# A change to a kernel

A Trainium2 kernel in raw Bass. Each change is traced through the code before it is run; then its result is given, and at the end why.

## The inputs

The reference program's inputs, by name, type and shape:

~~~text
x: float32 [100000, 96]
src: int32 [50000]
dst: int32 [50000]
edge_attr_96: float32 [50000, 96]
L0_gnn_W0: float32 [96, 96]
L0_gnn_b0: float32 [96]
L0_gnn_g0: float32 [96]
L0_gnn_be0: float32 [96]
L0_gnn_W1: float32 [96, 96]
L0_gnn_b1: float32 [96]
L0_gnn_g1: float32 [96]
L0_gnn_be1: float32 [96]
L1_gnn_W1: float32 [96, 96]
L1_gnn_b1: float32 [96]
L1_gnn_W2: float32 [96, 96]
L1_gnn_b2: float32 [96]
~~~

## The kernel

This version passes the check below. Parts that the changes do not touch are left out, as marked.

~~~python
import math
from collections import deque
from contextlib import ExitStack
import concourse.bass as bass
from concourse import mybir
class Item:
    def __init__(self, at, per, c, total):
        self.at, self.per, self.c, self.total = at, per, c, total
        self.index = c if at is None else at * per + c
    def of(self, ring, passes=0):
        slot = self.c % ring
        n = self.c // ring + passes * len(range(slot, self.total, ring))
# ... lines 13 to 17 left out
def run_steps(eng, per_turn, stages):
# ... lines 19 to 37 left out
    while t < end:
# ... lines 39 to 41 left out
        if stretch >= 3 and t > 0:
            with eng.Fori(t, t + stretch) as at:
# ... lines 44 to 154 left out
def gnn_kernel(nc, x, src, dst, edge_attr, w0, b0, g0, be0, w1, b1, g1, be1, mw1, mb1, mw2, mb2, out):
# ... lines 156 to 161 left out
    N, D = x.shape
    E = src.shape[0]
    P, S = 128, 8
    BLOCK = P * S
    BLOCKS = -(-N // BLOCK)
# ... lines 167 to 173 left out
    WIDE = D + 1
# ... lines 175 to 185 left out
    X_RING, Y_RING, HOTS, QUADS, ATTRS, ROWS_P = 10, 10, 6, 12, 5, 3
# ... lines 187 to 207 left out
    table0, table1, table2 = (nc.dram_tensor(n, (PADDED, w), fp32, kind="Internal").ap()
# ... lines 209 to 215 left out
        return v.rearrange("(a d) -> a d", a=1)
    def block_parts(it):
        return TAIL_P if it.last() else P
    def edge_parts(it):
        return TAIL_E if it.last() else P
    def groups(lag, stage):
        return (lag, stage, 4, GROUPS, 0, GROUPS)
    def behind(r, lead):
        z = lead + 4
        def at_step(d, k):
            return max(0, k - z - d)
        def blocks(d, stage, lo=0, hi=BLOCKS):
            return [(z + d, stage, 4, BLOCKS, lo, hi)]
        def halves(d, stage):
            return [(2 * z + d, stage, 8, 2 * BLOCKS, 0, 2 * BLOCKS)]
        return blocks, halves, at_step
    def first_blocks(lag, stage):
        return (lag, stage, 8, BLOCKS, 0, BLOCKS)
    def half(it):
        h, n = it.of(2)
        return it.c // 2 % 2, h, n
    def four_back(it):
        return it.at is not None or it.c >= 4
    ctx, held = ExitStack(), []
    with ctx:
        held.append(ctx)
        def sb(name, shape, dt=fp32):
            return held[-1].enter_context(nc.sbuf_tensor(name, shape, dt))
        def sbs(name, n, shape, dt=fp32):
            return [sb(f"{name}{i}_", shape, dt) for i in range(n)]
        def sem(name):
            return held[-1].enter_context(nc.semaphore(name))
        def sems(name, n):
            return [sem(f"{name}{i}") for i in range(n)]
        in_band = sb("in_band", [1, 1], i32)
        ps = [ctx.enter_context(nc.psum_tensor(f"ps{i}", [P, 2, 512], fp32)) for i in range(4)]
        ps_turn, ps_sum, ps_out = ps[0], ps[1], (ps[2], ps[3])
        lin_in, fast_weights, dst_in, src_in = sem("lin_in"), sem("fast_weights"), sem("dst_in"), sem("src_in")
        pool_set, pe_part, counted, deg_summed = sem("pool_set"), sem("pe_part"), sem("counted"), sem("deg_summed")
# ... lines 255 to 262 stand in the diff
        TURNED_EDGES, DEG_COUNTED, RANKED, TURNED_W1, TURNED_DST, TURNED_SRC, FITS_SUMMED = range(1, 8)
        fast = ExitStack()
        with fast:
            held.append(fast)
            ident_f = sb("ident_f", [P, P])
            node_at = sb("node_at", [P, S, P])
            w0a_f, mw2a_f = sb("w0a_f", [D + 1, D]), sb("mw2a_f", [D + 1, D])
            w1a_f, w1s_f = sb("w1a_f", [D + 3, D]), sb("w1s_f", [D, D])
            turn_w1 = sb("turn_w1", [D, 2])
            g0c_f, mw1s_f, mb1s_f = sb("g0c_f", [D, 1]), sb("mw1s_f", [D, D]), sb("mb1s_f", [D, 1])
            gain1_f, shift1_f = sb("gain1_f", [P, D]), sb("shift1_f", [P, D])
            dst_of, src_of = sb("dst_of", [P, SLOTS]), sb("src_of", [P, SLOTS], i32)
            ds2 = sb("ds2", [P, COLS, 2])
            starts = sb("starts", [1, SUPERS], i32)
            x_f = sbs("x_f", X_RING, [P, S, D])
            stat_a, stat_b = sbs("stat_a", 2, [P, COLS4, 3]), sbs("stat_b", 2, [P, COLS4, 3])
            scale_a, shift_a, var_a, rstd_a, var_c = (
                sbs(n, 2, [P, COLS4]) for n in ("scale_a", "shift_a", "var_a", "rstd_a", "var_c"))
            square_f, gap_f = (sb(n, [P, COLS4]) for n in ("square_f", "gap_f"))
            power_f = sbs("power_f", 3, [P, COLS4], i32)
            y_f = sbs("y_f", Y_RING, [P, S, D])
            rows_f = sbs("rows_f", 3, [P, 4 * S * (D + 3)])
            early = ExitStack()
            with early:
                held.append(early)
                ones = sb("ones", [P, P])
                edge_rows, edge_rowsf = sb("edge_rows", [P, 4, P], i32), sb("edge_rowsf", [P, 4, P])
                base_node = sb("base_node", [P, TILES])
                e_part, e_high, e_low, e_rel = (
                    sb(n, [P, TILES], i32) for n in ("e_part", "e_high", "e_low", "e_rel"))
                part_h, col_h = sb("part_h", [P, TILES], fp16), sb("col_h", [P, TILES], fp16)
                count_p, count_c = sb("count_p", [P, P, CHUNK], fp16), sb("count_c", [P, HOT_COLS, CHUNK], fp16)
                hot_p = sbs("hot_p", 2, [P, CHUNK * P], fp16)
                hot_c = sbs("hot_c", 2, [P, CHUNK * HOT_COLS], fp16)
                zeros_b = sb("zeros_b", [P, HALF], fp16)
                deg_f, root_f, recip_f, sq_f = (sb(n, [P, COLS]) for n in ("deg_f", "root_f", "recip_f", "sq_f"))
                cuts, counts = sb("cuts", [P, SUPERS]), sb("counts", [P, SUPERS])
                signs, deg_copy = sbs("signs", 2, [P, 4 * P]), sb("deg_copy", [P, COLS])
                bound, rank_f = sb("bound", [1, SUPERS]), sb("rank_f", [1, SUPERS])
# ... lines 302 to 313 left out
            x0_f = x_f + y_f
# ... lines 315 to 318 left out
            self_done, summed_f, skip_done, messages, out_done, quad_split, high_done = (
                sem(n) for n in ("self_done", "summed_f", "skip_done", "messages", "out_done",
                                 "quad_split", "high_done"))
            kept = sems("kept", X_RING)
            x_shifted, gained_f = sem("x_shifted"), sem("gained_f")
            pair_done, hot_ready_f, evicted, projected, tanh_done, normed_f = (
                sem(n) for n in ("pair_done", "hot_ready_f", "evicted", "projected", "tanh_done", "normed_f"))
            h_done, edges_relu, hide_mm, hidden_done, hidden_ones, out_mm = (
                sem(n) for n in ("h_done", "edges_relu", "hide_mm", "hidden_done", "hidden_ones", "out_mm"))
            held.pop()
        general = ExitStack()
        with general:
# ... lines 331 to 359 left out
            before = sb("before", [P, U, GROUP], bf16)
# ... lines 361 to 368 left out
            got = sbs("got", 4, [P, U, WIDE])
            attr = sbs("attr", 2, [P, U, D])
            message = sbs("message", 2, [P, U, D])
            summed = sbs("summed", 2, [P, U, WIDE])
            x_in = sbs("x_in", 4, [P, S, D])
            a_in = sbs("a_in", 2, [P, S * WIDE])
            scaled = sbs("scaled", 2, [P, S * WIDE])
            turned = sbs("turned", 2, [D + 2, BLOCK])
            hidden = sbs("hidden", 2, [D + 1, BLOCK])
            tanhs = sbs("tanhs", 4, [P, S, D])
            normed = sbs("normed", 2, [P, S, D])
            gained = sbs("gained", 2, [P, S, D])
            shifted = sbs("shifted", 2, [P, S, D])
            x1 = sbs("x1", 4, [P, S, D])
            x_ring = x_in + x1
            h_out = sbs("h_out", 4, [P, S * WIDE])
            x_plus_h = sbs("x_plus_h", 2, [P, S, D])
            stats = sbs("stats", 4, [P, S, 6])
            mean2, mdiff, m2sum, mdiff2, var, rstd, ln_a, ln_b = (
                sbs(n, 4, [P, S]) for n in ("mean2", "mdiff", "m2sum", "mdiff2", "var", "rstd", "ln_a", "ln_b"))
            stats_b = sbs("stats_b", 4, [P, S, 6])
            mean2_b, mdiff_b, m2sum_b, mdiff2_b, var_b, rstd_b, ln_b_b = (
                sbs(n + "_b", 4, [P, S]) for n in ("mean2", "mdiff", "m2sum", "mdiff2", "var", "rstd", "ln_b"))
            edges_in, EDGES_IN_0 = lin_in, 16 * 3
            weights_in, WEIGHTS_IN_0 = fast_weights, 16 * 12
            spare_zeroed, SPARE_ZEROED_0 = dst_in, 16 * SUPERS
            consts_ready, CONSTS_READY_0 = deg_summed, 1
            fill, FILL_0 = counted, SUPERS
            ones_ready, ONES_READY_0 = root_known, 2
            index_ready, INDEX_READY_0 = chunk_ready, len(CHUNKS)
            index_step, INDEX_STEP_0 = applied, BLOCKS
            tail_clear, TAIL_CLEAR_0 = chunk_used, len(CHUNKS)
            w1_ready, W1_READY_0 = src_in, 16 * SUPERS
            be0_w1, BE0_W1_0 = pe_part, FITS_SUMMED
            hot_ready = sems("hot_ready", 2)
            hot_part_ready = sems("hot_part_ready", 2)
            part_taken = sems("part_taken", 2)
            hot_used = sems("hot_used", 2)
            deg_ready, DEG_READY_0 = pool_set, SET_BANDS
# ... lines 408 to 415 stand in the diff
            d_ab = sem("d_ab")
            c_tanh, c_var, c_rstd, c_ab, c_applied, c_column, c_stored = (
                sems(n, 4) for n in ("c_tanh", "c_var", "c_rstd", "c_ab", "c_applied", "c_column", "c_stored"))
            p0_x = sems("p0_x", 8)
            d_shifted, d_gained, d_summed, d_skip, d_skip_stored = (
                sems(n, 2) for n in ("d_shifted", "d_gained", "d_summed", "d_skip", "d_skip_stored"))
            d_x, d_var, d_rstd, d_relu = (sems(n, 4) for n in ("d_x", "d_var", "d_rstd", "d_relu"))
            m_stored = sems("m_stored", 4)
            m_turned, m_evicted, m_mm1, m_hidden, m_mm2, m_out = (
                sems(n, 2) for n in ("m_turned", "m_evicted", "m_mm1", "m_hidden", "m_mm2", "m_out"))
            e_row, e_same, e_rows, e_step, e_mm, e_summed, e_added, e_attr, e_sum, e_msg = (
                sems(n, 2) for n in ("e_row", "e_same", "e_rows", "e_step", "e_mm", "e_summed", "e_added", "e_attr",
                                     "e_sum", "e_msg"))
            e_src, e_got = sems("e_src", 4), sems("e_got", 4)
            held.pop()
        def all_done(eng, ring_sems, total, passes, value):
            for j, s in enumerate(ring_sems):
                eng.wait_ge(s, value * passes * len(range(j, total, len(ring_sems))))
        def block_cols(i):
            return slice(i * S, (i + 1) * S)
        def slabs(t, w):
            return t[:, 0:S * w].rearrange("p (s d) -> p s d", s=S)
        def row_slabs(i, w):
            k = i % 4 * S * w
            return rows_f[i // 4 % 3][:, k:k + S * w].rearrange("p (s d) -> p s d", s=S)
        def batch_rows(n, w):
            return rows_f[n % 3][:, 0:4 * S * w].rearrange("p (c d) -> p c d", d=w)
        def batch_cols(n):
            return min(4, BLOCKS - 4 * n) * S
        def ends_batch(i):
            return i % 4 == 3 or i == BLOCKS - 1
        def stored_before(stage, n):
            blocks = sum(min(4, BLOCKS - 4 * m) for m in range(n % 3, BATCHES, 3))
            return 16 * (stage * blocks + sum(min(4, BLOCKS - 4 * m) for m in range(n % 3, n, 3)))
        def table_written(eng, stage):
            for j in range(3):
                eng.wait_ge(stored[j], stored_before(stage + 1, j))
        def parts_at(i):
            return TAIL_P if plan.at[i] == BLOCKS - 1 else P
# ... lines 455 to 457 left out
        def hot_free(eng, turn):
            if turn >= HOTS:
                b_layer, b_h = divmod(turn - HOTS, HOT_N)
                eng.wait_ge(pair_done, b_layer * PAIRS + plan.hot_last[b_h] + 1)
# ... lines 462 to 465 left out
            slot, n = quad_slot(layer, q)
            return 16 * sum(plan.quads[k % QUAD_N][3] for k in range(slot, n + 1, QUADS))
        def high_slot(layer, q):
            n = layer * QUAD_N + q
            return n % HIGHS, n
        def high_free(eng, turn):
            if turn >= HIGHS:
                b_layer, b_q = divmod(turn - HIGHS, QUAD_N)
                eng.wait_ge(pair_done, b_layer * PAIRS + plan.last_pair[b_q] + 1)
        def hot_view(slot, pw):
            return hot[slot][:, 0:S * pw].rearrange("e (s p) -> e s p", p=pw)
        def prologue_sync(sp):
            sp.dma_start(edge_rows[:, 0:3, :], dst[0:WHOLE * P].rearrange("(g p e) -> p g e", p=P, e=P)).then_inc(lin_in, 16)
            sp.wait_ge(dve_part, TAIL_CLEARED)
            sp.dma_start(edge_rows[0:FULL - WHOLE, 3, :], dst[WHOLE * P:FULL * P].rearrange("(p e) -> p e", e=P)
                         ).then_inc(lin_in, 16)
            sp.dma_start(edge_rows[FULL - WHOLE:FULL - WHOLE + 1, 3, 0:E - FULL * P], row(dst[FULL * P:E])
                         ).then_inc(lin_in, 16)
            for tile, w, b in ((w0a_f, w0, b0), (mw2a_f, mw2, mb2)):
                sp.dma_start(tile[0:D, :], w).then_inc(fast_weights, 16)
                sp.dma_start(tile[D:D + 1, :], row(b)).then_inc(fast_weights, 16)
            sp.dma_start(w1s_f[:, :], w1).then_inc(fast_weights, 16)
            sp.dma_start(w1a_f[D + 2:D + 3, :], row(b1)).then_inc(fast_weights, 16)
            sp.dma_start(mw1s_f[:, :], mw1).then_inc(fast_weights, 16)
            for tile, v in ((mb1s_f, mb1), (g0c_f, g0)):
                sp.dma_start(tile[:, :], v.rearrange("(d a) -> d a", a=1)).then_inc(fast_weights, 16)
            sp.dma_start(turn_w1[:, 1:2], be0.rearrange("(d a) -> d a", a=1)).then_inc(fast_weights, 16)
            for tile, v in ((gain1_f, g1), (shift1_f, be1)):
                sp.dma_start(tile[:, :], row(v).to_broadcast([P, D])).then_inc(fast_weights, 16)
            ring0 = len(x0_f)
            for i in range(BLOCKS + ring0):
                if i >= ring0:
                    k = i - ring0
                    if k == 0:
                        sp.wait_ge(dve_part, STARTS)
                    if k < SUPERS:
                        t_n, slot = plan.tiles_of[k], plan.slot_of[k]
                        r = sp.value_load(starts[0:1, k:k + 1], min_val=0, max_val=E - P * t_n)
                        for to, v, landed in ((dst_rows, dst, dst_in), (src_rows, src, src_in)):
# ... lines 505 to 510 stand in the diff
                if i < BLOCKS:
                    parts = parts_at(i)
                    sp.dma_start(x0_f[i % ring0][0:parts, :, :].rearrange("p s d -> p (s d)"),
                                 rows(x, plan.at[i], parts)).then_inc(x0_in[i // 4 % len(x0_in)], 16)
        def fast_sync(sp):
            for layer in range(2):
                table_written(sp, layer)
                w = (D + 1, D + 3)[layer]
                table, to, to_w = ((table0, table1, D + 3), (table1, table2, D + 2))[layer]
                lag = (9, 14)[layer]
                def load_in(i):
                    if i >= 4:
                        sp.wait_ge(self_done, layer * BLOCKS + i - 3)
                    sp.dma_start(in_f[i % 4][:, 0:S * w], rows(table, plan.at[i])).then_inc(in_ready[i % 4], 16)
                def load_x(i):
                    k = i % X_RING
                    if i >= X_RING:
                        if layer == 0:
                            sp.wait_ge(kept[k], 16 * (i // X_RING))
                        else:
                            sp.wait_ge(summed_f, i - X_RING + 1)
                    parts = parts_at(i)
                    sp.dma_start(x_f[k][0:parts, :, :].rearrange("p s d -> p (s d)"),
                                 rows((x, skip)[layer], plan.at[i], parts)).then_inc(x_in_f[k], 16)
                def keep_x(i):
                    k = i % X_RING
                    parts = parts_at(i)
                    sp.wait_ge(x_shifted, i + 1)
                    sp.dma_start(rows(skip, plan.at[i], parts),
                                 x_f[k][0:parts, :, :].rearrange("p s d -> p (s d)")).then_inc(kept[k], 16)
                if layer == 1:
                    for k in range(X_RING):
                        sp.wait_ge(kept[k], 16 * len(range(k, BLOCKS, X_RING)))
                for i in range(-3, BLOCKS + lag):
                    if i + 3 < BLOCKS:
                        load_in(i + 3)
                    j = i + (2, 1)[layer]
                    if 0 <= j < BLOCKS:
                        load_x(j)
# ... lines 550 to 552 left out
                    if k >= 0:
                        if layer == 0:
                            sp.wait_ge(applied, BLOCKS + k + 1)
                        sp.wait_ge(cols_done, (layer + 1) * BATCHES + k // 4 + 1)
                        sp.dma_start(rows(to, plan.at[k]), row_slabs(k, to_w).rearrange("p s d -> p (s d)")
                                     ).then_inc(stored[k // 4 % 3], 16)
# ... lines 559 to 582 left out
                                 y_f[k % Y_RING][0:parts, :, :].rearrange("p s d -> p (s d)")
                                 ).then_inc(out_stored[k % Y_RING], 16)
            for j in range(Y_RING):
                sp.wait_ge(out_stored[j], 16 * len(range(j, BLOCKS, Y_RING)))
        def prologue_pool(pool):
            pool.memset(ones[:, :], 1.0).then_inc(pool_set, 1)
            pool.memset(ident_f[:, :], 0.0).then_inc(pool_set, 1)
            pool.wait_ge(pool_set, SET_FILL)
            pool.affine_select(out=ident_f[:, :], in_=ident_f[:, :], compare_op=ALU.not_equal, fill=1.0,
                               base=0, pattern=[[-1, P]], channel_multiplier=1).then_inc(pool_set, 1)
            t = 0
            while t < TILES:
                lo, first = plan.spans[t][0], t
                while t < TILES and plan.spans[t][0] == lo:
                    t += 1
                last = pool.memset(base_node[:, first:t], float(lo * BLOCK))
            last.then_inc(pool_set, 1)
            pool.memset(zeros_b[:, :], 0.0)
            pool.iota(count_p[:, :, :], [[1, P], [0, CHUNK]], base=0, channel_multiplier=0,
                      allow_small_or_imprecise_dtypes=True)
            pool.iota(count_c[:, :, :], [[1, HOT_COLS], [0, CHUNK]], base=0, channel_multiplier=0,
                      allow_small_or_imprecise_dtypes=True).then_inc(pool_set, 1)
            for i, (t_n, (b, _)) in enumerate(zip(plan.tiles_of, plan.supers)):
                pool.memset(cuts[:, i:i + 1], 0.5 - b * BLOCK)
                last = pool.memset(bound[:, i:i + 1], float(E - P * t_n))
            last.then_inc(pool_set, 1)
            pool.iota(node_at[:, :, :], [[1, S], [S, P]], base=0, channel_multiplier=0,
                      allow_small_or_imprecise_dtypes=True)
            pool.memset(band_lo[:, :], 0.0)
            pool.memset(band_hi[:, :], 0.0).then_inc(pool_set, 1)
            pool.wait_ge(pool_set, SET_EMPTY)
            bands = sorted(plan.bands.items())
            first = len(bands) // 2
            def set_bands(some):
                for slot, (lo, hi) in some:
                    pool.memset(band_lo[:, slot:slot + 1], float(lo))
                    last = pool.memset(band_hi[:, slot:slot + 1], float(hi))
                if some[-1] == bands[-1]:
                    last.then_inc(pool_set, 1)
# ... lines 622 to 630 stand in the diff
                w = (D + 1, D + 3, D + 2)[layer]
                table = (table0, table1, table2)[layer]
                for q, (_, slot, _, n) in enumerate(plan.quads):
                    g, turn = quad_slot(layer, q)
                    if turn >= QUADS:
                        b_layer, b_q = divmod(turn - QUADS, QUAD_N)
                        pool.wait_ge(pair_done, b_layer * PAIRS + plan.last_pair[b_q] + 1)
                    for u in range(n):
                        pool.indirect_dma_start(
                            out=got_f[g][:, u * w:(u + 1) * w], out_offset=None, in_=table[:, :],
                            in_offset=bass.IndirectOffsetOnAxis(ap=src_of[:, slot + u:slot + u + 1], axis=0)
                        ).then_inc(quad_in[g], 16)
        def spread(eng, i):
            k, j = i % len(x0_f), i // 4 % 2
            eng.wait_ge(scales_done, i // 4 + 1)
            for s in range(ROWS_P):
# ... lines 647 to 653 stand in the diff
            def tick():
                if waiting and next(waiting[0], None) is None:
                    waiting.popleft()
            def rest():
                while waiting:
                    tick()
            def inverse_root(st, at, var_t, to, c):
                dve.wait_ge(v_step, at)
                dve.tensor_scalar(var_t[:, 0:c], st[:, 0:c, 2], 1.0 / D, EPS, ALU.mult, ALU.add).then_inc(v_step, 1)
                at = step.up()
                yield True
                dve.wait_ge(v_step, at)
                dve.tensor_scalar(power_f[0][:, 0:c], var_t[:, 0:c].bitcast(i32), -0.5, float(ROOT_GUESS), ALU.mult,
                                  ALU.add).then_inc(v_step, 1)
                at = step.up()
                for k in range(3):
                    y = power_f[k][:, 0:c].bitcast(fp32)
                    end = to if k == 2 else power_f[k + 1][:, 0:c].bitcast(fp32)
                    yield True
                    dve.wait_ge(v_step, at)
                    dve.tensor_tensor(square_f[:, 0:c], y, y, ALU.mult).then_inc(v_step, 1)
                    at = step.up()
                    yield True
                    dve.wait_ge(v_step, at)
                    dve.scalar_tensor_tensor(out=gap_f[:, 0:c], in0=square_f[:, 0:c], scalar=-0.5, in1=var_t[:, 0:c],
                                             op0=ALU.mult, op1=ALU.mult).then_inc(v_step, 1)
                    at = step.up()
                    yield True
                    dve.wait_ge(v_step, at)
                    dve.scalar_tensor_tensor(out=end, in0=gap_f[:, 0:c], scalar=1.5, in1=y, op0=ALU.add, op1=ALU.mult
                                             ).then_inc(v_step, 1)
                    at = step.up()
                yield True
                dve.wait_ge(v_step, at)
            def batch_free(stage, n):
                if stored_before(stage, n):
                    dve.wait_ge(stored[n % 3], stored_before(stage, n))
            mean_read = {}
            def moments(st, i, tile):
                if i % 4 == 0 and id(st) in mean_read:
                    dve.wait_ge(*mean_read[id(st)])
                for s in range(0, S, 2):
                    c = i % 4 * S + s
                    last = dve.bn_stats(st[:, c:c + 2, :].rearrange("p c k -> p (c k)"),
                                        tile[:, s:s + 2, :].rearrange("p c d -> p d c"))
                    if s < S - 2:
                        tick()
                if ends_batch(i):
                    last.then_inc(v_step, 1)
                    return step.up()
                return None
            def small0(n, at):
                c, j = batch_cols(n), n % 2
                cols = slice(4 * n * S, 4 * n * S + c)
                if n >= 2:
                    dve.wait_ge(applied, 4 * n - 4)
                yield from inverse_root(stat_a[j], at, var_a[j], rstd_a[j][:, 0:c], c)
                dve.tensor_tensor(scale_a[j][:, 0:c], rstd_a[j][:, 0:c], ds2[:, cols, 0], ALU.mult).then_inc(v_step, 1)
                at = step.up()
                yield True
                dve.wait_ge(v_step, at)
                dve.scalar_tensor_tensor(out=shift_a[j][:, 0:c], in0=stat_a[j][:, 0:c, 1], scalar=-1.0,
                                         in1=scale_a[j][:, 0:c], op0=ALU.mult, op1=ALU.mult).then_inc(scales_done, 1)
                mean_read[id(stat_a[j])] = scales_done, n + 1
                yield True
                batch_free(0, n)
                dve.tensor_copy(batch_rows(n, D + 1)[:, 0:c, D], ds2[:, cols, 1]).then_inc(cols_done, 1)
            def degrees():
                dve.memset(edge_rows[:, 3, :], -1).then_inc(dve_part, 1)
                dve.memset(dst_rows[:, :, :], -1)
                dve.memset(src_rows[:, :, :], 0).then_inc(dve_part, 1)
                dve.wait_ge(lin_in, 16 * 3)
                dve.tensor_copy(edge_rowsf[:, :, :], edge_rows[:, :, :]).then_inc(dve_part, 1)
                dve.wait_ge(pool_set, SET_BASES)
                dve.wait_ge(pe_part, TURNED_EDGES)
                dve.tensor_tensor(e_rel[:, :], ps[1][:, 0, 0:TILES], base_node[:, :], ALU.subtract).then_inc(v_step, 1)
                dve.wait_ge(v_step, step.up())
                dve.tensor_scalar(e_part[:, :], e_rel[:, :], 3, P - 1, ALU.arith_shift_right, ALU.bitwise_and)
                dve.tensor_scalar(e_high[:, :], e_rel[:, :], 10, 3, ALU.arith_shift_right, ALU.logical_shift_left)
                dve.tensor_scalar(e_low[:, :], e_rel[:, :], S - 1, None, ALU.bitwise_and).then_inc(v_step, 1)
                dve.wait_ge(v_step, step.up())
                dve.tensor_copy(part_h[:, :], e_part[:, :])
                dve.tensor_tensor(col_h[:, :], e_high[:, :], e_low[:, :], ALU.add).then_inc(v_step, 1)
                dve.wait_ge(v_step, step.up())
                dve.wait_ge(pool_set, SET_COUNTS)
                for m, (t, n, c) in enumerate(CHUNKS):
                    if m >= 2:
                        dve.wait_ge(chunk_used, m - 1)
                    dve.tensor_tensor(hot_p[m % 2][:, 0:P * n].rearrange("e (p t) -> e p t", t=n), count_p[:, :, 0:n],
                                      part_h[:, t:t + n].unsqueeze(1).to_broadcast([P, P, n]), ALU.is_equal)
                    dve.tensor_tensor(hot_c[m % 2][:, 0:c * n].rearrange("e (c t) -> e c t", t=n), count_c[:, 0:c, 0:n],
                                      col_h[:, t:t + n].unsqueeze(1).to_broadcast([P, c, n]), ALU.is_equal
                                      ).then_inc(chunk_ready, 1)
                dve.wait_ge(pe_part, DEG_COUNTED)
                for i, b, n in plan.runs:
                    h, c = divmod(b * S, HALF)
                    last = dve.tensor_scalar(deg_f[:, i * S:(i + n) * S], ps[0][:, h, c:c + n * S], 1.0, None, ALU.add)
                    if i + n in (16, BLOCKS):
# ... lines 752 to 804 left out
            def first_pass():
                for i in range(BLOCKS):
                    k, n = i % len(x0_f), i // 4
                    dve.wait_ge(x0_in[n % len(x0_in)], 16 * (n // len(x0_in) * 4 + len(range(4 * n, min(4 * n + 4, BLOCKS)))))
                    at = moments(stat_a[n % 2], i, x0_f[k])
# ... lines 810 to 816 left out
            def layers():
# ... lines 818 to 837 left out
                def one_hots(layer, i):
                    for m in plan.pairs_at[i]:
                        h, begun = plan.hot_of[m]
                        if begun:
# ... lines 842 to 852 left out
                def small1(layer, n, at):
                    c, j = batch_cols(n), n % 2
                    cols = slice(4 * n * S, 4 * n * S + c)
                    if n >= 2:
                        if layer == 0:
                            dve.wait_ge(applied, BLOCKS + 4 * n - 4)
                        else:
                            dve.wait_ge(normed_f, 4 * n - 4)
                    else:
                        dve.wait_ge(applied, (layer + 1) * BLOCKS)
                    yield from inverse_root(stat_a[j], at, var_a[j], rstd_a[j][:, 0:c], c)
                    if layer == 1:
                        dve.scalar_tensor_tensor(out=shift_a[j][:, 0:c], in0=stat_a[j][:, 0:c, 1], scalar=-1.0,
                                                 in1=rstd_a[j][:, 0:c], op0=ALU.mult, op1=ALU.mult).then_inc(scales_done, 1)
                        mean_read[id(stat_a[j])] = scales_done, 2 * BATCHES + n + 1
                        return
                    dve.tensor_tensor(scale_a[j][:, 0:c], rstd_a[j][:, 0:c], ds2[:, cols, 0], ALU.mult
                                      ).then_inc(scales_done, 1)
                    yield True
                    batch_free(1, n)
                    dve.wait_ge(scales_done, (layer + 1) * BATCHES + n + 1)
                    dve.scalar_tensor_tensor(out=batch_rows(n, D + 3)[:, 0:c, D], in0=stat_a[j][:, 0:c, 1], scalar=1.0,
                                             in1=scale_a[j][:, 0:c], op0=ALU.mult, op1=ALU.mult).then_inc(v_step, 1)
                    mean_read[id(stat_a[j])] = v_step, step.up()
                    yield True
                    dve.tensor_copy(batch_rows(n, D + 3)[:, 0:c, D + 1:D + 3], ds2[:, cols, :]).then_inc(cols_done, 1)
                def small2(n, at):
# ... lines 880 to 882 left out
                    dve.scalar_tensor_tensor(out=rows_n[:, 0:c, D], in0=stat_b[j][:, 0:c, 1], scalar=-1.0,
                                             in1=rows_n[:, 0:c, D + 1], op0=ALU.mult, op1=ALU.mult).then_inc(cols_done, 1)
                    mean_read[id(stat_b[j])] = cols_done, 2 * BATCHES + n + 1
                def shift_x(i):
                    k = i % X_RING
                    dve.wait_ge(x_in_f[k], 16 * (i // X_RING + 1))
                    if i < X_RING:
                        dve.wait_ge(applied, BLOCKS)
# ... lines 891 to 893 left out
                for layer in range(2):
                    one_hots(layer, 0)
                    for i in range(BLOCKS + (3 if layer == 0 else 9)):
# ... lines 897 to 909 left out
                        if layer == 1 and 0 <= k < BLOCKS:
# ... lines 911 to 915 left out
                            j, to = k % X_RING, row_slabs(k, D + 2)
# ... lines 917 to 920 left out
                            dve.tensor_tensor(to[:, :, 0:D], y_f[k % Y_RING][:, :, :], x_f[j][:, :, :], ALU.add
# ... lines 922 to 924 left out
                            at = moments(stat_b[k // 4 % 2], k, to[:, :, 0:D])
# ... lines 926 to 947 left out
                    dve.wait_ge(skip_done, i + 1)
                    dve.scalar_tensor_tensor(out=o, in0=ps[3][:, :, 0:HS], scalar=0.0, in1=o, op0=ALU.max, op1=ALU.add
                                             ).then_inc(out_done, 1)
                table_written(dve, 2)
                for t in hid_f:
                    last = dve.memset(t[D:D + 1, :], 1.0)
                last.then_inc(hidden_ones, 1)
                take_messages(0)
                one_hots(2, 0)
                for i in range(BLOCKS + 3):
                    if i >= 3:
                        finish(i - 3)
                    if i + 1 < BLOCKS:
                        take_messages(i + 1)
                        one_hots(2, i + 1)
                    if i < BLOCKS:
                        skip(i)
            return degrees, first_pass, layers
        def prologue_scalar(act):
            act.wait_ge(lin_in, 16 * 3)
            act.wait_ge(pool_set, SET_RANKS)
            for i in range(SUPERS):
                if i >= 2:
                    act.wait_ge(counted, i - 1)
                act.activation(signs[i % 2][:, :], edge_rows[:, :, :].rearrange("p g e -> p (g e)"), ACT.Sign,
                               bias=cuts[:, i:i + 1], accum_out=counts[:, i:i + 1]).then_inc(counted, 1)
            act.wait_ge(dve_part, DEG_FIRST)
            act.activation(root_f[:, 0:FIRST_COLS], deg_f[:, 0:FIRST_COLS], ACT.Sqrt).then_inc(root_known, 1)
            act.wait_ge(dve_part, DEG_ALL)
            act.activation(root_f[:, FIRST_COLS:COLS], deg_f[:, FIRST_COLS:COLS], ACT.Sqrt).then_inc(root_known, 1)
            act.activation(deg_copy[:, :], deg_f[:, :], ACT.Identity, accum_out=deg_sum[:, :]).then_inc(deg_summed, 1)
            def batch_free(stage, n):
                if stored_before(stage, n):
                    act.wait_ge(stored[n % 3], stored_before(stage, n))
            for i in range(BLOCKS):
                k, n = i % len(x0_f), i // 4
                to = row_slabs(i, D + 1)
                act.wait_ge(scales_done, n + 1)
                if i % 4 == 0:
# ... lines 987 to 996 stand in the diff
                    act.wait_ge(stored[n % 3], stored_before(stage, n))
            def evict(layer, i):
                w = (D + 1, D + 3, D)[layer]
                done = layer * BLOCKS + i
                act.wait_ge(pair_done, layer * PAIRS + plan.pairs_at[i][-1] + 1)
                if layer < 2 and i >= 2:
                    act.wait_ge(projected, layer * BLOCKS + i - 1)
                if layer == 2 and i >= 2:
                    act.wait_ge(hide_mm, 2 * (i - 1))
                act.copy(z_f[i % 2][0:w, :].rearrange("p (h c) -> p h c", h=2), ps[done % 2][0:w, :, :]
                         ).then_inc(evicted, 1)
            def tanh(layer, i):
                act.wait_ge(projected, layer * BLOCKS + i + 1)
                if i >= Y_RING:
                    if layer == 0:
                        act.wait_ge(applied, BLOCKS + i - Y_RING + 1)
                    else:
                        act.wait_ge(summed_f, i - Y_RING + 1)
                for s in range(S):
                    k = s % 4 * D
                    last = act.activation(y_f[i % Y_RING][:, s, :], ps[2 + i % 2][:, s // 4, k:k + D], ACT.Tanh,
                                          scale=ds2[:, i * S + s, 0:1])
                last.then_inc(tanh_done, 1)
            def scale_rows(i):
                n = i // 4
                to, y = row_slabs(i, D + 3), y_f[i % Y_RING]
                act.wait_ge(scales_done, BATCHES + n + 1)
                if i % 4 == 0:
                    batch_free(1, n)
                for s in range(S):
                    c = i % 4 * S + s
                    last = act.activation(to[:, s, 0:D], y[:, s, :], ACT.Copy, scale=scale_a[n % 2][:, c:c + 1])
                last.then_inc(applied, 1)
            def normalize(i):
                n = i // 4
                y = y_f[i % Y_RING]
                act.wait_ge(scales_done, 2 * BATCHES + n + 1)
                for s in range(S):
                    c = i % 4 * S + s
                    last = act.activation(y[:, s, :], y[:, s, :], ACT.Identity, bias=shift_a[n % 2][:, c:c + 1],
                                          scale=rstd_a[n % 2][:, c:c + 1])
# ... lines 1038 to 1058 left out
            def edge_relu(i):
                for q in plan.quads_at[i]:
# ... lines 1061 to 1063 left out
                    for u in range(n):
                        k = u * (D + 2)
                        last = act.activation(got_f[g][:, k:k + D], got_f[g][:, k:k + D], ACT.Relu,
                                              bias=got_f[g][:, k + D:k + D + 1], scale=got_f[g][:, k + D + 1:k + D + 2])
                    last.then_inc(edges_relu, 1)
            def relu_own(i):
# ... lines 1070 to 1075 left out
                for s in range(S):
                    last = act.activation(x_f[i % X_RING][:, s, :], own[:, s, 0:D], ACT.Relu, bias=own[:, s, D:D + 1],
                                          scale=own[:, s, D + 1:D + 2])
                last.then_inc(h_done, 1)
            def hide(i):
                for h in range(2):
# ... lines 1082 to 1084 left out
                    act.activation(hid_f[i % 2][0:D, h * HB:(h + 1) * HB], ps[2][0:D, h, :], ACT.Relu,
                                   bias=mb1s_f[:, :]).then_inc(hidden_done, 1)
# ... lines 1087 to 1136 left out
        def fast_tensor(pe):
# ... lines 1138 to 1172 left out
            def project(layer, i):
                w = (D + 1, D + 3)[layer]
                to = ps[2 + i % 2]
# ... lines 1176 to 1180 left out
                for s in range(S):
                    last = pe.matmul(to[:, s // 4, s % 4 * D:(s % 4 + 1) * D], z_f[i % 2][0:w, s * P:(s + 1) * P],
# ... lines 1183 to 1218 left out
        def general_sync(sp):
# ... lines 1220 to 1249 left out
            def store0(it):
                j, n = it.of(4)
                sp.wait_ge(c_applied[j], n + 1)
                sp.sem_inc(sp_begun, 1)
# ... lines 1254 to 1256 left out
            def one_round(r, lead):
# ... lines 1258 to 1274 left out
                def group_added(it):
# ... lines 1276 to 1278 left out
                    sp.sem_inc(sp_begun, 1)
# ... lines 1280 to 1311 left out
                def store(it):
# ... lines 1313 to 1315 left out
                    else:
                        sp.wait_ge(c_applied[q], it.of(4, r + 1)[1] + 1)
                        sp.sem_inc(sp_begun, 1)
# ... lines 1319 to 1354 left out
        def shift_x(eng):
            def stage(it):
                j, n = it.of(2)
                q, m = it.of(4)
                eng.wait_ge(d_x[q], 16 * (m + 1))
                eng.wait_ge(d_summed[j], n)
                eng.tensor_tensor(shifted[j][:, :, :], x_in[q][:, :, :],
# ... lines 1362 to 1364 left out
        def add_skip(eng):
            def stage(it):
                j, n = it.of(2)
                q, m = it.of(4)
                eng.wait_ge(d_relu[q], m + 1)
                eng.wait_ge(d_skip_stored[j], 16 * n)
                eng.tensor_tensor(x_plus_h[j][:, :, :], x1[q][:, :, :], wide(h_out[q], D), ALU.add
                                  ).then_inc(d_skip[j], 1)
            return stage
        def evict(eng, copy, r):
            def stage(it):
                j, n = it.of(2, r)
                eng.wait_ge(c_turned[j], n + 1)
                eng.wait_ge(c_mm[j], n)
# ... lines 1379 to 1382 left out
        def general_pool(pool):
# ... lines 1384 to 1393 left out
            def hot_parts(it):
# ... lines 1395 to 1397 left out
                pool.sem_inc(begun, 1)
# ... lines 1399 to 1414 left out
            def one_round(r, lead):
# ... lines 1416 to 1418 left out
                def scatter(it):
# ... lines 1420 to 1423 left out
                    pool.sem_inc(begun, 1)
# ... lines 1425 to 1431 left out
                def gather(it):
                    j, n = it.of(4, r)
                    pool.wait_ge(e_src[j], n + 1)
                    pool.sem_inc(begun, 1)
# ... lines 1436 to 1452 left out
        def general_vector(dve):
# ... lines 1454 to 1545 left out
            def copy_scaled(to, of):
                return dve.tensor_scalar(to, of, 1.0, None, ALU.mult)
            def one_round(r, lead):
# ... lines 1549 to 1600 left out
                def scale(it):
# ... lines 1602 to 1671 left out
                if r == 0:
                    stages += blocks(0, scale) + blocks(6, scales1)
                    stages += blocks(6, column) + blocks(4, stats1)
                    stages += blocks(1, evict(dve, copy_scaled, r), at_step(1, GROUPS))
                elif r == 1:
                    early = at_step(0, GROUPS)
                    stages += blocks(0, scale) + blocks(6, scales1) + blocks(8, gain)
# ... lines 1679 to 1685 left out
        def general_scalar(act):
# ... lines 1687 to 1695 left out
            def relu0(it):
# ... lines 1697 to 1700 left out
                for i in range(ROWS_V, S):
                    act.activation(wide(h_out[j], D)[:, i, :], x_ring[it.of(8)[0]][:, i, :], ACT.Relu,
                                   bias=ln_b[j][:, i:i + 1], scale=ln_a[j][:, i:i + 1])
                act.activation(h_out[j][:, 0:ROWS_V * D], tanhs[j][:, 0:ROWS_V, :].rearrange("p s d -> p (s d)"), ACT.Relu
                               ).then_inc(c_applied[j], 1)
            run_steps(act, 8, [first_blocks(2, relu0)])
            def one_round(r, lead):
# ... lines 1708 to 1732 left out
                def apply(it):
                    q, m = it.of(4, r + 1)
                    act.wait_ge(c_ab[q], 2 * m + 2)
                    if r == 1:
                        j, n = it.of(2)
                        act.wait_ge(d_gained[j], n)
                        to = normed[j][:, :, :]
                    else:
                        act.wait_ge(c_stored[q], 32 * m)
                        to = wide(h_out[q], WIDE)
                    for i in range(S):
                        last = act.activation(to[:, i, 0:D], tanhs[q][:, i, :], ACT.Identity,
                                              bias=ln_b[q][:, i:i + 1], scale=ln_a[q][:, i:i + 1])
                    last.then_inc(c_applied[q], 1)
                def apply2(it):
# ... lines 1748 to 1754 left out
                    for i in range(S):
                        last = act.activation(wide(h_out[q], D)[:, i, :], x1[q][:, i, :], ACT.Relu,
                                              bias=ln_b_b[q][:, i:i + 1], scale=rstd_b[q][:, i:i + 1])
# ... lines 1758 to 1764 left out
                def hide(it):
# ... lines 1766 to 1769 left out
                    act.activation(hidden[j][0:D, h * HB:(h + 1) * HB], ps_out[0][0:D, h, :],
                                   ACT.Relu, bias=mb1s[:, :]).then_inc(m_hidden[h], 1)
# ... lines 1772 to 1877 left out
        def either(eng, fast_path, general_path):
            eng.wait_ge(dve_part, FLAGGED)
            flag = eng.value_load(in_band[0:1, 0:1], min_val=0, max_val=1)
            with eng.If(flag > 0):
                fast_path()
            with eng.Else():
# ... lines 1884 to 1922 left out
~~~

## The check

Each version is built for the chip and then run in the instruction-level simulator with its race detector on. The run must end, and the outputs must be finite and agree with the reference within bounds. A version can fail by a data race, a semaphore race, a deadlock, NaN or inf, wrong values, a read of memory that it has not written, or a refusal by the build. The simulator fills memory that was never written with NaN and refuses most reads of bytes that still belong to an earlier tile.

## Change 1, to the kernel above

~~~diff
--- before.py
+++ after.py
@@ -255,8 +255,8 @@
         dve_part, chunk_ready, chunk_used, root_known, v_step = (
             sem(n) for n in ("dve_part", "chunk_ready", "chunk_used", "root_known", "v_step"))
         stored, x0_in = sems("stored", 3), sems("x0_in", (X_RING + Y_RING) // 4)
-        applied, cols_done, scales_done, spread_done = (
-            sem(n) for n in ("applied", "cols_done", "scales_done", "spread_done"))
+        applied, cols_done, scales_done, spread_done, spread_step = (
+            sem(n) for n in ("applied", "cols_done", "scales_done", "spread_done", "spread_step"))
         TAIL_CLEARED, CLEARED, EDGES_READY, DEG_FIRST, DEG_ALL, STARTS, W1_READY, DST_READY, SRC_READY, FITS, FLAGGED = (
             range(1, 12))
         SET_ONES, SET_FILL, SET_IDENT, SET_BASES, SET_COUNTS, SET_RANKS, SET_EMPTY, SET_BANDS = range(1, 9)
@@ -408,8 +408,7 @@
             deg_root, DEG_ROOT_0 = dve_part, FLAGGED
             newton_step, NEWTON_STEP_0 = cols_done, BATCHES
             dis_ready = sem("dis_ready")
-            begun = sem("begun")
-            sp_begun = sem("sp_begun")
+            begun, sp_begun = spread_step, spread_step
             c_in, c_scaled, c_turned, c_evicted, c_mm = (
                 sems(n, 2) for n in ("c_in", "c_scaled", "c_turned", "c_evicted", "c_mm"))
             c_step, d_step = sem("c_step"), sem("d_step")
@@ -505,6 +504,7 @@
                             sp.dma_start(to[slot % P:slot % P + t_n, slot // P, :],
                                          v[ds(r, P * t_n)].rearrange("(t e) -> t e", e=P)).then_inc(landed, 16)
                     sp.wait_ge(applied, k + 1)
+                    sp.wait_ge(spread_done, k + 1)
                     sp.wait_ge(cols_done, k // 4 + 1)
                     sp.dma_start(rows(table0, plan.at[k]), row_slabs(k, D + 1).rearrange("p s d -> p (s d)")
                                  ).then_inc(stored[k // 4 % 3], 16)
@@ -622,9 +622,12 @@
             set_bands(bands[:first])
             for i in range(BLOCKS):
                 spread(pool, i)
+                if i >= 1:
+                    spread_relu(pool, i - 1)
                 if first < len(bands):
                     set_bands(bands[first:first + 5])
                     first += 5
+            spread_relu(pool, BLOCKS - 1)
         def fast_pool(pool):
             for layer in range(3):
                 table_written(pool, layer)
@@ -647,7 +650,14 @@
                 c = i % 4 * S + s
                 last = eng.tensor_scalar(x0_f[k][:, s, :], x0_f[k][:, s, :], scale_a[j][:, c:c + 1],
                                          shift_a[j][:, c:c + 1], ALU.mult, ALU.add)
-            last.then_inc(spread_done, 1)
+            last.then_inc(spread_step, 1)
+        def spread_relu(eng, i):
+            k, n = i % len(x0_f), i // 4
+            if i % 4 == 0 and stored_before(0, n):
+                eng.wait_ge(stored[n % 3], stored_before(0, n))
+            eng.wait_ge(spread_step, i + 1)
+            eng.tensor_scalar(row_slabs(i, D + 1)[:, 0:ROWS_P, 0:D], x0_f[k][:, 0:ROWS_P, :], 0.0, None, ALU.max
+                              ).then_inc(spread_done, 1)
         def vector_parts(dve):
             step = Count()
             waiting = deque()
@@ -987,10 +997,9 @@
                     batch_free(0, n)
                 for s in range(ROWS_P, S):
                     c = i % 4 * S + s
-                    act.activation(to[:, s, 0:D], x0_f[k][:, s, :], ACT.Relu, bias=shift_a[n % 2][:, c:c + 1],
-                                   scale=scale_a[n % 2][:, c:c + 1])
-                act.wait_ge(spread_done, i + 1)
-                act.activation(to[:, 0:ROWS_P, 0:D], x0_f[k][:, 0:ROWS_P, :], ACT.Relu).then_inc(applied, 1)
+                    last = act.activation(to[:, s, 0:D], x0_f[k][:, s, :], ACT.Relu, bias=shift_a[n % 2][:, c:c + 1],
+                                          scale=scale_a[n % 2][:, c:c + 1])
+                last.then_inc(applied, 1)
         def fast_scalar(act):
             def batch_free(stage, n):
                 if stored_before(stage, n):
~~~

### Trace

1. Hunks in order.
- 255: one new semaphore `spread_step`, allocated next to `spread_done`.
- 408: `begun` and `sp_begun` stop being own semaphores and both name `spread_step`.
- 505: SP adds `sp.wait_ge(spread_done, k + 1)` before storing block k to `table0` and before reloading `x0_f[k % 20]`.
- 622: Pool issues `spread_relu(pool, i - 1)` after `spread(pool, i)`, plus a last one for BLOCKS - 1.
- 647: `spread` now increments `spread_step`. The new `spread_relu` reads `x0_f` slabs 0..2, writes `row_slabs` slabs 0..2 and increments `spread_done`.
- 987: ACT loses its wait on `spread_done` and its Relu over slabs 0..2. `applied` now rides on the slab 7 activation.

2. Operand check of the new Pool instruction. The output is `row_slabs(i, D + 1)[:, 0:ROWS_P, 0:D]`, SBUF fp32, shape [128, 3, D] with slab step D + 1. The input is `x0_f[k][:, 0:ROWS_P, :]`, SBUF fp32, of the same shape. The scalar is the immediate 0.0 with max. No PSUM is touched, so the rule that GpSimd has no PSUM access is kept. The partition comes from dim 0 alone. No new SBUF buffer exists.

3. Is the in-place result in `x0_f` finished before the relu reads it? `spread` ends with `last.then_inc(spread_step, 1)`, and `spread_relu` has `eng.wait_ge(spread_step, i + 1)`. For i = 0 Pool runs spread(0), spread(1), then waits for 1. The affine instructions for slabs 0 and 1 of block i carry no increment of their own. Each Q7 core serves its own 16 partitions in order, and the increment on slab 2 comes when all eight cores have finished it, so each core has passed slabs 0 and 1. Closed. The last trip, `spread_relu(pool, BLOCKS - 1)`, waits for BLOCKS, which spread(BLOCKS - 1) supplies.

4. Are the rows free when Pool writes them? `rows_f[i // 4 % 3]` repeats every 12 blocks. At i = 12, n = 3, `stored_before(0, 3)` = 16 * 4 = 64, and Pool waits for `stored[0]` at 64, which is all four stores of batch 0. For i = 13..15 the earlier wait in Pool's program covers the same slot. For n = 0..2 the value is 0 and the slot is fresh. ACT writes slabs 3..7 and DVE writes column D, so no bytes overlap. This holds.

5. Does SP store complete rows? It needs ACT's slabs, Pool's slabs and DVE's column. It waits for `applied` k + 1, `spread_done` k + 1 and `cols_done` k // 4 + 1. The load into `x0_f[i % 20]` at i = 20 follows those waits for k = 0. That covers DVE too, because scales come after moments. The reload is ordered.

6. Can Pool's new wait on `stored` hang? Storing batch 0 requires `spread_done` 4, and Pool has issued spread_relu(3) by trip i = 4, long before the wait at spread_relu(12), issued on trip i = 13. SP reaches k = 0 at its trip 20 and waits for `STARTS`. ACT already had the same `batch_free(0, 3)` wait, so the passing version also needed STARTS before batch 3. The band memsets that follow now come later. Where DVE waits for SET_BANDS is left out, so nothing printed shows a cycle.

7. The aliased names. General path lines print `pool.sem_inc(begun, 1)` and `sp.sem_inc(sp_begun, 1)`, and no printed line waits for either. Could SP's increment meet Pool's prologue wait for `spread_step`? SP leaves its prologue only after the store of block BLOCKS - 1, which waits for `spread_done` BLOCKS. That count arrives from the final `spread_relu`, after its `spread_step` wait. Pool's own general increments come later in Pool's program. The two sets of increments never meet a pending prologue wait. Some general lines are left out, so a wait there cannot be excluded, but none is printed.

8. The removed block took `act.wait_ge(spread_done, i + 1)` with it. Until now `applied` >= m implied that Pool's spread of block m - 1 was complete. Which waits for `applied` relied on that? SP's is repaired by its new wait. The other prologue one is in `small0`: `if n >= 2: dve.wait_ge(applied, 4 * n - 4)`.

9. What that wait guards: j = n % 2, and DVE then writes `scale_a[j]` and `shift_a[j]` (besides `var_a[j]` and `rstd_a[j]`). Those were last read for batch n - 2. Readers on other engines are ACT, `bias=shift_a[n % 2]`, `scale=scale_a[n % 2]`, and Pool in `spread`: `scale_a[j][:, c:c + 1], shift_a[j][:, c:c + 1]` with j = i // 4 % 2. With n = 2: DVE waits for `applied` >= 4 and writes `scale_a[0]`, columns 0..31. Pool's spread of blocks 0..3 reads columns such as c = 24..26 for block 3. ACT reaches applied = 4 from its slabs 3..7 alone, and nothing in its printed loop waits for Pool any longer.

10. Is Pool ordered with that DVE write some other way? `scales_done` goes from DVE to Pool only. `x0_in` for blocks 8..11 is loaded at SP trips below 20, before any wait on `spread_done`. `batch_free(0, n)` is placed after the scale and shift writes, and for n = 2 it is empty. `mean_read` uses `scales_done`, DVE's own increment. So for n = 2 no printed chain reaches Pool.

11. Middle trip, n = 6: DVE waits for `applied` >= 20 and writes `scale_a[0]`, last read by Pool for blocks 16..19. Loads of blocks 24..27 follow SP's `spread_done` waits for k = 4..7 only. DVE's previous `batch_free(0, 5)` needs the stores of batch 2, so Pool through block 11. ACT's `batch_free(0, 4)` needs batch 1. Blocks 16..19 on Pool remain unordered. Lines 810 to 816 of `first_pass` are left out, but the old code had no need of a Pool wait there.

12. Later reuse of `x_f`, `y_f` and scale buffers in the layers: `table_written` requires every store, hence `spread_done` BLOCKS, before `load_x` and the gathers. `small1` writes scales only after statistics on data that come from the gathered tables. These are ordered. The fault is confined to `small0`.

13. Weighing: the rows, the reloads and the aliased semaphore hold on the printed lines. The scale and shift buffers do not. DVE rewrites `scale_a[j]` and `shift_a[j]` while Pool's reads of batch n - 2 have no order against it, from n = 2 on. BLOCKS exceeds 16 as `i + n in (16, BLOCKS)` suggests, so the trip exists. Wrong values would need Pool to be actually late, while the missing order exists on every schedule. The forecast is a data race between DVE's write and Pool's read.

Verdict before the run: it fails with a data race (chance of passing: 10 in 100).

### Result

The version failed with a data race.

~~~text
RaceCondition: Single-core race (core 0)
WRITE(scale_a0_) without proper synchronization with prior op READ(scale_a0_) which is Pool instruction #641, but this WRITE is only synchronized with Pool instructions through #183.
Prior Instruction I-6321 :  PL TensorScalarPtr wait:S[scales_done]>=1 out=[dt.float32@x_f0__set:[[768, 128], [1, 96]]] in=[dt.float32@x_f0__set:[[768, 128], [1, 96]], dt.float32@scale_a0__set:[[32, 128], [1, 1]], dt.float32@shift_a0__set:[[32, 128], [1, 1]]] op0=AluOpType.mult reverse0=False op1=AluOpType.add reverse1=False apply_transpose=False is_tensor_scalar_addr=False is_scalar_tensor_tensor=False is_tensor_tensor_scan=False negate_second_output=False 
Current Instruction I-13893 : DVE TensorTensor wait:S[v_step]>=52 out=[dt.float32@scale_a0__set:[[32, 128], [1, 32]]] in=[dt.float32@rstd_a0__set:[[32, 128], [1, 32]], dt.float32@ds2_set+128:[[1568, 128], [2, 32]]] op=AluOpType.mult  update:S[v_step]++1
~~~

## Trying a fix

Steps 8 to 10 found it: the DVE TensorTensor I-13893 writes `scale_a0_`, read by Pool #641 (I-6321), while DVE is ordered only through Pool #183. `small0` must wait for Pool's spreads of batch n - 2; `spread_step` counts exactly those reads.

~~~diff
--- before.py
+++ after.py
@@ -718,4 +718,5 @@
                 if n >= 2:
                     dve.wait_ge(applied, 4 * n - 4)
+                    dve.wait_ge(spread_step, 4 * n - 4)
                 yield from inverse_root(stat_a[j], at, var_a[j], rstd_a[j][:, 0:c], c)
                 dve.tensor_tensor(scale_a[j][:, 0:c], rstd_a[j][:, 0:c], ds2[:, cols, 0], ALU.mult).then_inc(v_step, 1)
~~~

Batch n - 2 ends at block 4n - 5, so the count 4n - 4 covers all its Pool reads of both buffers. Pool reaches that spread with scales through batch n - 2 and stores through batch n - 5, which ACT's wait already needed, so no cycle appears. The general increments on the aliased semaphore come after these waits. What remains is a left-out reader of `applied`, or general-path ordering that relied on the removed wait. Chance of passing: 84 in 100.

The patched version passed the check.

The run confirms that no race is left in what the check ran, though the patched version was not run on a chip. The patch cures the fault. It keeps the Relu move, and gives up only DVE's freedom to start batch n's scales before Pool has spread batch n - 2, an order the passing kernel already had. The printed lines show no other place to mend. General-path order still rests partly on left-out lines, and nothing printed shows whether the check ran that path.

## Why change 1 failed

The rule that two engines' accesses to the same bytes, at least one of them a write, must be ordered comes from the message. Before the change `act.wait_ge(spread_done, i + 1)` stood in front of `applied`, so that one count vouched for Pool's reads as well as ACT's. The Trainium skill's architecture page calls unsynced concurrent access a real hazard, so a late Pool on a chip could apply batch 2's scale to batch 0's blocks (not run).

The trace in hindsight. The forecast was right. Steps 8 to 10 decided it, and n = 2 is the very trip in the message. Step 9 is false in "nothing in its printed loop waits for Pool any longer": ACT's `batch_free(0, n)` waits for `stored` from n = 3, and SP's stores now wait for `spread_done`. At n = 2 that wait is empty, so the finding stands. Step 13's BLOCKS above 16 was a guess; the `ds2` row of 1568 gives 784 columns, hence 98 blocks. Steps 6, 7 and 11 leaned on left-out lines. The pass of the patched version settles, for what the check ran in the simulator, the doubts about the new `stored` wait and the aliased semaphore.

To carry over. When a wait is dropped from an engine whose semaphore others use, list every wait on that semaphore and ask which third engine's work it used to cover, including reads of small scale and shift buffers.
